# A change to a kernel

A Trainium2 kernel in Tile for eight cores. Each change is traced through the code before it is run; then its result is given, and at the end why.

## The inputs

From the reference program:

~~~python
kernel_name = 'mk_adaln_d1_jaxref_r8_4c51af'
~~~

The reference program's inputs, by name, type and shape, before any split over the cores:

~~~text
L0_attn_x: bfloat16 [1, 2048, 256]
L0_attn_in_proj_w: bfloat16 [1160, 256]
L0_attn_conv_w: bfloat16 [640, 4]
L0_attn_conv_b: bfloat16 [640]
L0_attn_dt_bias: bfloat16 [8]
L0_attn_A_log: bfloat16 [8]
L0_attn_D: bfloat16 [8]
L0_attn_norm_w: bfloat16 [512]
L0_attn_out_proj_w: bfloat16 [256, 512]
L0_ffn_router_w: bfloat16 [256, 64]
L0_ffn_router_bias: bfloat16 [64]
L0_ffn_wg: bfloat16 [64, 256, 64]
L0_ffn_wu: bfloat16 [64, 256, 64]
L0_ffn_wd: bfloat16 [64, 64, 256]
L0_ffn_swg: bfloat16 [2, 256, 256]
L0_ffn_swu: bfloat16 [2, 256, 256]
L0_ffn_swd: bfloat16 [2, 256, 256]
L0_c: bfloat16 [1, 256]
L0_wmod: bfloat16 [256, 1536]
~~~

## The kernel

This version passes the check below. Parts that the changes do not touch are left out, as marked.

~~~python
import contextlib
import numpy as np
import ml_dtypes
import concourse.bass as bass
from concourse import mybir
from concourse.libnrt import PhysicalAddress
from concourse.replica_groups import get_dma_mask_from_physical, logical_to_physical_core_id
BF = mybir.dt.bfloat16
F32 = mybir.dt.float32
ACT = mybir.ActivationFunctionType
ALU = mybir.AluOpType
NC8 = 8
ALL = [list(range(NC8))]
def input_shard_spec():
    return {}
def _tables():
    i = np.arange(128)
    ident = np.eye(128, dtype=np.float32)
    U = (i[:, None] > i[None, :]).astype(np.float32)
    V = (i[:, None] <= i[None, :]).astype(np.float32)
# ... lines 21 to 29 stand in the diff
    for r in range(NC8):
        core[r, :, 0] = float(r > 0)
        core[r, :, 1] = (jj < r)
        for k in range(NC8):
            core[r, k, 2:130] = ((jj < k) & (k < r))
    return cb, core
def kernel(tc, ins, outs):
    nc = tc.nc
    cb_np, core_np = _tables()
    cb_d = nc.inline_tensor(cb_np, name="k_cb")
    core_d = nc.inline_tensor(core_np, name="k_core")
    out = outs[0]
    x_d = ins["L0_attn_x"]
    pools = []
    def mkpool(**kw):
        p = tc.tile_pool(**kw)
        pools.append(p)
        return p.__enter__()
    cst = mkpool(name="cst", bufs=1)
    wk = mkpool(name="wk", bufs=1)
    act_pool = mkpool(name="actp", bufs=12)
    sg_pool = mkpool(name="sgp", bufs=3)
    ps = mkpool(name="ps", bufs=6, space=bass.MemoryType.PSUM)
    pa = mkpool(name="pa", bufs=1, space=bass.MemoryType.PSUM)
    dr = mkpool(name="dr", bufs=1, space=bass.MemoryType.DRAM)
    def psum(shape, dt=F32):
        return ps.tile(shape, dt, tag="b", name="psb")
    V = nc.vector
    S = nc.scalar
    G = nc.gpsimd
    T = nc.tensor
    def mm(o, l, r, start, stop):
        return T.matmul(o, l, r, start=start, stop=stop)
    SY = nc.sync
    BID = mybir.EngineType
    stack = contextlib.ExitStack()
    stack.enter_context(tc.manual_schedule(engines={BID.PE, BID.DVE, BID.Activation, BID.SP}))
    S.preload_act_table_set("natural_log_exp_and_others")
    cT = cst.tile([128, 2], BF, name="cT")
    S.dma_start(cT[:], ins["L0_c"][0, :].rearrange("(k p) -> p k", p=128))
    cw = cst.tile([128, 5, 4], BF, name="cw")
    S.dma_start(cw[:], ins["L0_attn_conv_w"][:, :].rearrange("(t p) k -> p t k", p=128))
    cbA = cst.tile([128, 192], BF, name="cbA")
    S.dma_start(cbA[:], cb_d[:, 0:192])
    ident = cbA[:, 0:128]
# ... lines 75 to 80 stand in the diff
    xt = wk.tile([128, 2, 256], BF, name="xt")
    SY.dma_start(xt[:], x_d[0, bass.ds(pid * 256, 256), :].rearrange("(t p) d -> p t d", p=128))
# ... lines 83 to 105 stand in the diff
    rw = cst.tile([128, 2, 64], BF, name="rw")
    SY.dma_start(rw[:], ins["L0_ffn_router_w"][:, :].rearrange("(p k) e -> p k e", k=2))
    swg = cst.tile([128, 2, 2, 256], BF, name="swg")
    SY.dma_start(swg[:], ins["L0_ffn_swg"][:, :, :].rearrange("s (p k) h -> p s k h", k=2))
    swu = cst.tile([128, 2, 2, 256], BF, name="swu")
# ... lines 111 to 124 stand in the diff
    for c in range(NCH):
        wgs.append(cst.tile([128, EC, 2, 64], BF, name=f"wg{c}"))
        wus.append(cst.tile([128, EC, 2, 64], BF, name=f"wu{c}"))
        wds.append(cst.tile([128, EC // 2, 256], BF, name=f"wd{c}"))
    def load_gu0(c):
        es = slice(c * EC, (c + 1) * EC)
        return [SY.dma_start(wgs[c][:], ins["L0_ffn_wg"][es, :, :].rearrange("e (p k) f -> p e k f", k=2))]
    def load_gu1(c):
        es = slice(c * EC, (c + 1) * EC)
        return [SY.dma_start(wus[c][:], ins["L0_ffn_wu"][es, :, :].rearrange("e (p k) f -> p e k f", k=2))]
    def load_gu(c):
        return load_gu0(c) + load_gu1(c)
    def load_d(c):
        es = slice(c * EC, (c + 1) * EC)
        return [SY.dma_start(wds[c][:], ins["L0_ffn_wd"][es, :, :].rearrange("(i a) f d -> (a f) i d", a=2))]
    acc = [pa.tile([128, 512], F32, name=f"acc{t}") for t in range(2)]
    warm = cst.tile([128, 512], BF, name="warm")
    V.memset(warm[:], 0.0)
# ... lines 143 to 154 stand in the diff
    V.reciprocal(csl[:, 2, :], csl[:, 1, :])
    cs = cst.tile([128, 2], BF, name="cs")
    V.tensor_mul(cs[:], csl[:, 2, :], cT[:])
    csb = cst.tile([128, 2, 128], BF, name="csb")
    md = cst.tile([128, 12], F32, name="md")
    mdp = cst.tile([128, 4], F32, name="mdp")
    def modmm(m, mps):
        sec = m // 2
        for k in range(2):
            if sec in (3, 4):
                l = wmod[:, k, sec * 256 + (m % 2):(sec + 1) * 256:2]
            else:
                l = wmod[:, k, m * 128:(m + 1) * 128]
            mm(mps[:, m:m + 1], l, cs[:, k:k + 1], k == 0, k == 1)
    dg = cst.tile([128, 4, 4, 128], BF, name="dg")
    dgx = cst.tile([128, 4, 192], BF, name="dgx")
    cwf = cst.tile([128, 5, 4], F32, name="cwf")
    def mkdg(eng, ft, k):
        o, i = (dg[:, ft, k, :], ident) if ft < 4 else (dgx[:, k, :], identx)
        if eng is S:
            S.mul(o, i, cwf[:, ft, k:k + 1])
        else:
            eng.tensor_scalar_mul(o, i, cwf[:, ft, k:k + 1])
    V.tensor_copy(cwf[:], cw[:])
    for k in range(4):
# ... lines 180 to 203 stand in the diff
    V.bn_aggr(ag1[:, 1, 0:2], st1[:, 1, :])
    V.bn_stats(st1[0:4, 2, :], xh[:])
    V.bn_aggr(ag1[0:4, 2, 0:2], st1[0:4, 2, :])
    S.activation(ag1[:, 0:2, 2], ag1[:, 0:2, 1], ACT.Ln, bias=epsb[:, 0:1])
    S.activation(ag1[:, 0:2, 3], ag1[:, 0:2, 2], ACT.Exp, scale=-0.5)
    S.activation(ag1[0:4, 2, 2:3], ag1[0:4, 2, 1:2], ACT.Ln, bias=epsb[0:4, 0:1])
    S.activation(ag1[0:4, 2, 3:4], ag1[0:4, 2, 2:3], ACT.Exp, scale=-0.5)
# ... lines 211 to 243 stand in the diff
        p = psum([128, 260])
        for kd in range(2):
            mm(p[:, 0:259], winT[:, kd, 512 + ft * 128:512 + (ft + 1) * 128], hT[:, kd, 1:260], kd == 0, kd == 1)
        up[ft] = p
    def uev(ft, eng):
        (S.copy if eng is S else V.tensor_copy)(ub[:, ft, 0:259], up[ft][:, 0:259])
# ... lines 250 to 280 stand in the diff
                mm(acc[t][:, ft * 128:(ft + 1) * 128], ub[:, ft, t * 128 + k:t * 128 + k + 128], dg[:, ft, k, :], False, k == 3 and ft == 3)
# ... lines 282 to 341 stand in the diff
        p = psum([128, 2, 256])
        for i in range(2):
            ft = i2 * 2 + i
            for kd in range(2):
                mm(p[:, i, :], winT[:, kd, ft * 128:(ft + 1) * 128], hT[:, kd, 4:260], kd == 0, kd == 1)
        sg_p.append(p)
    def silux(t, hf):
        c = slice(hf * 256, hf * 256 + 256)
        S.activation(xs[:, t, c], acc[t][:, c], ACT.Silu)
    def mkxd(t, hf):
# ... lines 352 to 361 stand in the diff
    mkxd(0, 0)
# ... lines 363 to 371 stand in the diff
            c = slice(hf * 256, hf * 256 + 256)
            mm(sp[:, c], Bs[:, t, :], xd[:, t, c], t == 1 and hf == 0, t == 0 and hf == 1)
    pBT = psum([64, 256], BF)
# ... lines 375 to 388 stand in the diff
        for d in ds:
            if len(stream) >= 3:
                gated(d, stream[-3].ins.name)
            if after is not None:
# ... lines 393 to 416 stand in the diff
    Gm = wk.tile([128, 384], BF, name="Gm")
# ... lines 418 to 433 stand in the diff
    M1 = wk.tile([128, 8, 128], BF, name="M1")
    sdo = wk.tile([128, 4, 256], BF, name="sdo")
    Cp = wk.tile([128, 4, 256], BF, name="Cp")
    for i2 in range(2):
        p = psum([128, 2, 256])
        for j in range(2):
            i = i2 * 2 + j
            for hh in range(2):
                q = slice(hh * 64, (hh + 1) * 64)
                h = 2 * i + hh
                mm(p[q, j, :], abf[:, 0, h:h + 1].to_broadcast([128, 64]), V1b, True, False)
                mm(p[q, j, 128:256], abf[:, 1, h:h + 1].to_broadcast([128, 64]), Vb, False, True)
        S.activation(sdo[:, i2 * 2:i2 * 2 + 2, :], p[:], ACT.Exp)
    for t in range(2):
        ts_ = slice(t * 128, (t + 1) * 128)
        G.tensor_mul(Cp[:, :, ts_], sdo[:, :, ts_], CT[:, ts_].unsqueeze(1).to_broadcast([128, 4, 128]))
    for hp in range(4):
        p = psum([128, 2, 256])
        for j in range(2):
            h = hp * 2 + j
            mm(p[:, j, :], aU[:, 0, h, :], V1b, True, False)
            mm(p[:, j, 128:256], abf[:, 1, h:h + 1].to_broadcast([128, 128]), Vb, False, True)
        S.activation(L0[:, hp * 2:hp * 2 + 2, :], p[:], ACT.Exp)
        if hp % 2:
            c = slice(hp * 2 - 2, hp * 2 + 2)
            V.tensor_mul(M0[:, c], L0[:, c], Gm[:, 0:256].unsqueeze(1).to_broadcast([128, 4, 256]))
    yps = [psum([128, 4, 128]) for _ in range(2)]
    sin_p = psum([128, 4, 64])
    sin = wk.tile([128, 4, 64], BF, name="sin")
    yf = wk.tile([128, 2, 4, 128], BF, name="yf")
    ysq = wk.tile([128, 2, 4, 128], BF, name="ysq")
    l1p = []
    for hq in range(2):
        p = psum([128, 4, 128])
        for j in range(4):
            mm(p[:, j, :], aU[:, 1, hq * 4 + j, :], Vb, True, True)
        S.activation(L1[:, hq * 4:hq * 4 + 4, :], p[:], ACT.Exp)
    for i in range(4):
# ... lines 472 to 478 stand in the diff
    woT = cst.tile([128, 4, 256], BF, name="woT")
    for t in range(2):
        for i in range(4):
            mm(yps[t][:, i, :], xD[:, t, i * 128:(i + 1) * 128], ident, i == 0, False)
    def ydiag(t, s_, m_):
        for i in range(4):
            for hh in range(2):
                h = i * 2 + hh
                mm(yps[t][hh * 64:(hh + 1) * 64, i, :], xdt[:, s_, h * 64:(h + 1) * 64], m_(h), False, False)
    def yoff(t):
        for i in range(4):
            for hh in range(2):
                q = slice(hh * 64, (hh + 1) * 64)
                mm(yps[t][q, i, :], sin[q, i, :], Cp[q, i, t * 128:(t + 1) * 128], False, i == 3)
    ydiag(0, 0, lambda h: M0[:, h, 0:128])
# ... lines 494 to 503 stand in the diff
            S.mul(woT[:, e2 * 2 + j, :], wop[e2][:, j, :], nwf[:, e2 * 2 + j:e2 * 2 + j + 1])
    for hq in range(2):
        c = slice(hq * 4, hq * 4 + 4)
        V.tensor_mul(M1[:, c], L1[:, c], Gm[:, 256:384].unsqueeze(1).to_broadcast([128, 4, 128]))
    V.tensor_mul(yf[:, 0], yps[0][:], sg[:, :, 0:128])
    V.tensor_mul(ysq[:, 0], yf[:, 0], yf[:, 0])
    ydiag(1, 0, lambda h: M0[:, h, 128:256])
    yoff_first = False
    ydiag(1, 1, lambda h: M1[:, h, :])
    yoff(1)
    V.tensor_mul(yf[:, 1], yps[1][:], sg[:, :, 128:256])
    V.tensor_mul(ysq[:, 1], yf[:, 1], yf[:, 1])
    z2 = wk.tile([128, 2, 256], BF, name="z2")
    rr = wk.tile([128, 2, 2], F32, name="rr")
    onec = onesb[:, 0:1]
    h2T = wk.tile([128, 2, 256], BF, name="h2T")
    st2 = wk.tile([128, 2, 6], F32, name="st2")
    ag2 = wk.tile([128, 2, 4], F32, name="ag2")
    x1 = wk.tile([128, 2, 256], F32, name="x1")
    op = [psum([128, 256]) for _ in range(2)]
    vps = [psum([128, 2]) for _ in range(2)]
    def vsum(t):
        for i in range(4):
            mm(vps[t][:, 0:1], ysq[:, t, i, :], onec, i == 0, i == 3)
    def oproj(t):
        for i in range(4):
            mm(op[t][:], yf[:, t, i, :], woT[:, i, :], i == 0, i == 3)
    def rstd(t):
        S.activation(rr[:, 0, t:t + 1], vps[t][:, 0:1], ACT.Ln, bias=epsb[:, 1:2], scale=1.0 / 512)
        S.activation(rr[:, 1, t:t + 1], rr[:, 0, t:t + 1], ACT.Exp, scale=-0.5)
    for t in range(2):
        oproj(t)
        vsum(t)
        rstd(t)
    for t in range(2):
        V.scalar_tensor_tensor(x1[:, t, :], op[t][:], rr[:, 1, t:t + 1], xt[:, t, :], ALU.mult, ALU.add)
        V.bn_stats(st2[:, t, :], x1[:, t, :])
        V.bn_aggr(ag2[:, t, 0:2], st2[:, t, :])
        S.activation(ag2[:, t, 2:3], ag2[:, t, 1:2], ACT.Ln, bias=epsb[:, 0:1])
        S.activation(ag2[:, t, 3:4], ag2[:, t, 2:3], ACT.Exp, scale=-0.5)
    V.tensor_copy(csb[:], cs[:].unsqueeze(2).to_broadcast([128, 2, 128]))
    for t in range(2):
        V.tensor_scalar(z2[:, t, :], x1[:, t, :], ag2[:, t, 0:1], ag2[:, t, 3:4], ALU.subtract, ALU.mult)
    dummy(5)
    h2p = [psum([128, 256], BF) for _ in range(2)]
    for t in range(2):
        for k in range(2):
            T.transpose(h2p[k][:, t * 128:(t + 1) * 128], z2[:, t, k::2], ident)
    V.tensor_scalar(h2T[:, 0, :], h2p[0][:], mdp[:, 2:3], md[:, 6:7], ALU.mult, ALU.add)
    h2ev = S.activation(h2T[:, 1, :], h2p[1][:], ACT.Identity, bias=md[:, 7:8], scale=mdp[:, 3:4])
    combT = wk.tile([64, 256], BF, name="combT")
    comb_d = dr.tile([64, 256], BF, name="comb_d")
    cbts = [wk.tile([128, 8, 256], BF, name=f"cbt{c}") for c in range(4)]
    lps = psum([128, 2, 64])
    for t in range(2):
        for k in range(2):
            mm(lps[:, t, :], h2T[:, k, t * 128:(t + 1) * 128], rw[:, k, :], k == 0, k == 1)
    NG = 18
    LAG = 8
    acts = {}
    pgu = {}
    def gu_mm(g):
        pg = psum([128, 2, 256])
        pu = psum([128, 2, 256])
        for (pp, sw, ws) in ((pg, swg, wgs), (pu, swu, wus)):
            for m in range(2):
                for k in range(2):
                    if g < 2:
                        l = sw[:, g, k, m * 128:(m + 1) * 128]
                        mm(pp[:, m, :], l, h2T[:, k, :], k == 0, k == 1)
                    else:
                        i = (g - 2) * 2 + m
                        c, r = divmod(i, EC // 2)
                        for a in range(2):
                            mm(pp[a * 64:(a + 1) * 64, m, :], ws[c][:, 2 * r + a, k, :], h2T[:, k, :], k == 0, k == 1)
        pgu[g] = (pg, pu)
    def gu_ew(g):
        pg, pu = pgu.pop(g)
        sgt = sg_pool.tile([128, 2, 256], BF, name="sgt")
        S.activation(sgt[:], pg[:], ACT.Silu)
# ... lines 584 to 586 left out
    def scale(g):
# ... lines 588 to 593 left out
    def down(g, ts):
        at = acts[g]
        for t in ts:
            for m in range(2):
                if g < 2:
                    r = swd[:, g * 2 + m, :]
# ... lines 600 to 603 left out
                mm(acc[t][:, 0:256], at[:, m, t * 128:(t + 1) * 128], r, g == 0 and m == 0, g == NG - 1 and m == 1)
# ... lines 605 to 608 left out
    for t in range(2):
        V.reduce_max(sm[t][:, 8:9], lps[:, t, :], axis=mybir.AxisListType.X)
        V.tensor_scalar_mul(sm[t][:, 9:10], sm[t][:, 8:9], -1.0)
    for t in range(2):
        S.activation(lb[t][:, 1, :], lps[:, t, :], ACT.Exp, bias=sm[t][:, 9:10])
    S.preload_act_table_set("silu_and_others")
    for t in range(2):
        V.tensor_add(lb[t][:, 0, :], lps[:, t, :], rb[:])
        V.max(sm[t][:, 0:8], lb[t][:, 0, :])
    for t in range(2):
        V.scalar_tensor_tensor(lb[t][:, 2, :], lb[t][:, 0, :], sm[t][:, 3:4], lb[t][:, 1, :], ALU.is_ge, ALU.mult, accum_out=sm[t][:, 10:11])
# ... lines 620 to 622 left out
    cps = psum([64, 256], BF)
    for t in range(2):
        T.transpose(cps[:, t * 128:(t + 1) * 128], cm[t][:], ident)
    V.tensor_copy(combT[:], cps[:])
    G.dma_start(comb_d[:], combT[:])
    cv = comb_d[:, :].rearrange("(i a) t -> a i t", a=2)
    for c in range(4):
        for a in range(2):
            G.dma_start(cbts[c][a * 64:(a + 1) * 64, :, :], cv[a, c * 8:(c + 1) * 8, :].unsqueeze(0).to_broadcast([64, 8, 256]))
    gu_ew(0)
    gu_ew(1)
    gb = cst.tile([128, 4, 256], F32, name="gb")
    gath = wk.tile([128, 2, 8, 256], BF, name="gath")
    for r in range(8):
        gated(G.memset(gath[:, :, r, :], 0.0), h2ev.ins.name)
    for b in range(1, NG // 2):
# ... lines 639 to 642 left out
        for g in dn:
            scale(g)
        if b == NG // 2 - 1:
            for g in range(NG - LAG, NG - LAG + 3):
                scale(g)
# ... lines 648 to 651 left out
        if b == 2:
            gps = psum([128, 256])
            for k in range(2):
                mm(gps[:], csb[:, k, :], wmod[:, k, 1280:1536], k == 0, k == 1)
            V.tensor_copy(gb[:, 3, :], gps[:])
        if b == 3:
            clampg(gb[:, 2, :], gb[:, 0, :], gb[:, 1, :], gb[:, 3, :])
    rest = range(NG - LAG, NG)
    for g in range(NG - LAG + 3, NG):
        scale(g)
# ... lines 662 to 664 left out
    def fin(t):
        V.tensor_mul(of[:, t, :], acc[t][:, 0:256], gb[:, 2, :])
# ... lines 667 to 673 left out
    with tc.collective(replica_groups=ALL, shared_outs=[gath[:]], sems=2) as c2:
        for t in range(2):
            s2 = c2.sems[t]
            for arm in tc.SwitchCoreId([mybir.EngineType.Pool], n=128):
# ... lines 678 to 687 left out
                else:
# ... lines 689 to 691 left out
                    c2.remote_dma(gath[:, t, r, :], o2[t][:], remote_sem=s2,
# ... lines 693 to 696 left out
    stack.close()
    for p in reversed(pools):
        p.__exit__(None, None, None)
~~~

## The check

Each version is built for the chip and then run in the instruction-level simulator with its race detector on. The run must end, and the outputs must be finite and agree with the reference within bounds. A version can fail by a data race, a semaphore race, a deadlock, NaN or inf, wrong values, a read of memory that it has not written, or a refusal by the build. The simulator fills memory that was never written with NaN and refuses most reads of bytes that still belong to an earlier tile. Tile gives a tile its slot at its first write; tiles of one tag take their slots in the order in which the code first writes them, while other ready work may be reordered; a deadlock over slots is found when the kernel is built.

## Change 1, to the kernel above

~~~diff
--- before.py
+++ after.py
@@ -21,9 +21,7 @@
     one = np.ones((128, 128), np.float32)
     dup = ident[:, 64:128]
     nhi = i % 16
-    m = np.arange(64)
-    dm = np.stack([(m[None, :] == (nhi * 4 + nlo)[:, None]) for nlo in range(4)], axis=1)
-    dm = dm.astype(np.float32).reshape(128, 256)
+    dm = (np.arange(16)[None, :] == nhi[:, None]).astype(np.float32)
     cb = np.concatenate([ident, dup, U, V, one, V, dm], axis=1).astype(ml_dtypes.bfloat16)
     core = np.zeros((NC8, 128, 130), np.float32)
     jj = i // 16
@@ -75,6 +73,7 @@
     identx = cbA[:, 0:192]
     wmod = cst.tile([128, 2, 1536], BF, name="wmod")
     wm_v = ins["L0_wmod"][:, :].rearrange("(k p) m -> p k m", p=128)
+    SY.dma_start(wmod[:, :, 0:512], wm_v[:, :, 0:512])
     win = cst.tile([128, 9, 256], BF, name="win")
     ipw = ins["L0_attn_in_proj_w"]
     pid = SY.partition_id()
@@ -83,23 +82,25 @@
     xh = wk.tile([4, 256], BF, name="xh")
     SY.dma_start(xh[:], x_d[0, bass.ds((pid * 256 + 2044) % 2048, 4), :])
     SY.dma_start(win[:, 4:9, :], ipw[512:1152, :].rearrange("(t p) d -> p t d", p=128))
-    SY.dma_start(wmod[:, :, 0:512], wm_v[:, :, 0:512])
+    wdtr = cst.tile([8, 256], BF, name="wdtr")
+    SY.dma_start(wdtr[:], ipw[1152:1160, :])
+    cbB = cst.tile([128, 528], BF, name="cbB")
+    SY.dma_start(cbB[:], cb_d[:, 192:720])
+    Ub = cbB[:, 0:128]
+    Vb = cbB[:, 128:256]
+    V1b = cbB[:, 128:384]
+    maskG = cbB[:, 128:512]
+    dm = cbB[:, 512:528]
+    onesb = cbB[:, 256:384]
+    SY.dma_start(win[:, 0:4, :], ipw[0:512, :].rearrange("(t p) d -> p t d", p=128))
     core = cst.tile([128, 130], F32, name="core")
     SY.dma_start(core[:], core_d[bass.ds(pid, 1), :, :].rearrange("a p c -> p (a c)"))
     flag = core[:, 0:1]
     valid = core[:, 1:2]
     sel = core[0:8, 2:130]
-    wdtr = cst.tile([8, 256], BF, name="wdtr")
-    SY.dma_start(wdtr[:], ipw[1152:1160, :])
-    cbB = cst.tile([128, 768], BF, name="cbB")
-    SY.dma_start(cbB[:], cb_d[:, 192:960])
-    Ub = cbB[:, 0:128]
-    Vb = cbB[:, 128:256]
-    V1b = cbB[:, 128:384]
-    maskG = cbB[:, 128:512]
-    dm = cbB[:, 512:768]
-    onesb = cbB[:, 256:384]
-    SY.dma_start(win[:, 0:4, :], ipw[0:512, :].rearrange("(t p) d -> p t d", p=128))
+    cbCb = cst.tile([128, 1], BF, name="cbCb")
+    for hh in range(2):
+        SY.dma_start(cbCb[hh * 64:(hh + 1) * 64, :], ins["L0_attn_conv_b"][576:640].unsqueeze(1))
     SY.dma_start(wmod[:, :, 512:1536], wm_v[:, :, 512:1536])
     wor = cst.tile([128, 2, 512], BF, name="wor")
     SY.dma_start(wor[:], ins["L0_attn_out_proj_w"][:, :].rearrange("(t p) e -> p t e", p=128))
@@ -111,14 +112,9 @@
     SY.dma_start(swu[:], ins["L0_ffn_swu"][:, :, :].rearrange("s (p k) h -> p s k h", k=2))
     hv = cst.tile([128, 3, 8], BF, name="hv")
     G.dma_start(hv[:, 1, :], ins["L0_attn_A_log"][:].partition_broadcast(128))
+    cbr = cst.tile([1, 640], BF, name="cbr")
+    G.dma_start(cbr[:], ins["L0_attn_conv_b"][:].unsqueeze(0))
     G.dma_start(hv[:, 0, :], ins["L0_attn_dt_bias"][:].partition_broadcast(128))
-    cbr = cst.tile([1, 704], BF, name="cbr")
-    G.dma_start(cbr[:, 0:640], ins["L0_attn_conv_b"][:].unsqueeze(0))
-    G.dma_start(hv[:, 2, :], ins["L0_attn_D"][:].partition_broadcast(128))
-    nwT = cst.tile([128, 4], BF, name="nwT")
-    G.dma_start(nwT[:], ins["L0_attn_norm_w"][:].rearrange("(t p) -> p t", p=128))
-    rb = cst.tile([128, 64], BF, name="rb")
-    G.dma_start(rb[:], ins["L0_ffn_router_bias"][:].partition_broadcast(128))
     NCH = 8
     EC = 64 // NCH
     wgs, wus, wds = [], [], []
@@ -143,12 +139,16 @@
     epsb = cst.tile([128, 2], F32, name="epsb")
     V.memset(epsb[:, 0:1], 1e-5)
     V.memset(epsb[:, 1:2], 1e-6)
+    onesf = cst.tile([128, 128], F32, name="onesf")
+    V.memset(onesf[:], 1.0)
+    lw = wk.tile([128, 8, 112], BF, name="lw")
+    V.memset(lw[:], 0.0)
     def dummy(n, cols=512):
         for _ in range(n):
             mm(acc[1][:, 0:cols], warm[:, 0:128], warm[:, 0:cols], True, True)
     def gated(d, name):
         tc.add_manual_dep(d.ins, name, mybir.DependencyInfo(mybir.DependencyClass.Sync, mybir.DependencyReason.DATA), reason="order")
-    dummy(10)
+    dummy(9)
     csl = cst.tile([128, 4, 2], F32, name="csl")
     S.activation(csl[:, 0, :], cT[:], ACT.Exp, scale=-1.0)
     V.tensor_scalar_add(csl[:, 1, :], csl[:, 0, :], 1.0)
@@ -180,24 +180,36 @@
         mkdg(V, 0, k)
     for k in range(4):
         mkdg(S, 1, k)
+    for ft in (2, 3):
+        for k in range(4):
+            mkdg(G, ft, k)
+    G.dma_start(hv[:, 2, :], ins["L0_attn_D"][:].partition_broadcast(128))
+    nwT = cst.tile([128, 4], BF, name="nwT")
+    G.dma_start(nwT[:], ins["L0_attn_norm_w"][:].rearrange("(t p) -> p t", p=128))
+    rb = cst.tile([128, 64], BF, name="rb")
+    G.dma_start(rb[:], ins["L0_ffn_router_bias"][:].partition_broadcast(128))
+    An = cst.tile([128, 8], F32, name="An")
+    S.activation(An[:], hv[:, 1, :], ACT.Exp)
     z = wk.tile([128, 2, 256], BF, name="z")
     zh = wk.tile([4, 256], BF, name="zh")
     st1 = wk.tile([128, 3, 6], F32, name="st1")
     ag1 = wk.tile([128, 3, 4], F32, name="ag1")
     winT = cst.tile([128, 2, 1160], BF, name="winT")
+    mps = psum([128, 12])
+    for m in range(4):
+        modmm(m, mps)
+    dummy(3)
     wtp = []
     for kd in range(2):
         p = psum([128, 640], BF)
         for j, t in enumerate(range(4, 9)):
             T.transpose(p[:, j * 128:(j + 1) * 128], win[:, t, kd * 128:(kd + 1) * 128], ident)
         wtp.append(p)
-    dummy(1)
     wdp = psum([128, 2, 8], BF)
     for kd in range(2):
         T.transpose(wdp[:, kd, :], wdtr[:, kd * 128:(kd + 1) * 128], ident[0:8, 0:8])
-    mps = psum([128, 12])
-    for m in range(4):
-        modmm(m, mps)
+    V.tensor_copy(md[:, 0:4], mps[:, 0:4])
+    V.tensor_scalar_add(mdp[:, 0:2], md[:, 2:4], 1.0)
     V.bn_stats(st1[:, 0, :], xt[:, 0, :])
     V.bn_stats(st1[:, 1, :], xt[:, 1, :])
     V.bn_aggr(ag1[:, 0, 0:2], st1[:, 0, :])
@@ -211,33 +223,28 @@
     for t in range(2):
         V.tensor_scalar(z[:, t, :], xt[:, t, :], ag1[:, t, 0:1], ag1[:, t, 3:4], ALU.subtract, ALU.mult)
     V.tensor_scalar(zh[:], xh[:], ag1[0:4, 2, 0:1], ag1[0:4, 2, 3:4], ALU.subtract, ALU.mult)
-    V.tensor_copy(md[:, 0:4], mps[:, 0:4])
-    V.tensor_scalar_add(mdp[:, 0:2], md[:, 2:4], 1.0)
     S.copy(winT[:, 0, 512:1152], wtp[0][:])
     V.tensor_copy(winT[:, :, 1152:1160], wdp[:])
     onesr = cbB[0:1, 256:384]
     hT = wk.tile([128, 2, 260], BF, name="hT")
     hp_ = [psum([128, 260], BF) for _ in range(2)]
     for t in range(2):
+        mm(acc[t][:], onesr, cbr[:, 0:512], True, False)
+    for t in range(2):
         for kd in range(2):
             T.transpose(hp_[kd][:, 4 + t * 128:4 + (t + 1) * 128], z[:, t, kd * 128:(kd + 1) * 128], ident)
     for kd in range(2):
         T.transpose(hp_[kd][:, 0:4], zh[:, kd * 128:(kd + 1) * 128], ident[0:4, 0:4])
-    for t in range(2):
-        mm(acc[t][:], onesr, cbr[:, 0:512], True, False)
     V.tensor_scalar(hT[:, 0, 0:260], hp_[0][:, 0:260], mdp[:, 0:1], md[:, 0:1], ALU.mult, ALU.add)
     S.activation(hT[:, 1, 0:260], hp_[1][:, 0:260], ACT.Identity, bias=md[:, 1:2], scale=mdp[:, 1:2])
     V.tensor_copy(winT[:, 1, 512:1152], wtp[1][:])
-    An = cst.tile([128, 8], F32, name="An")
-    S.activation(An[:], hv[:, 1, :], ACT.Exp)
-    for ft in (2, 3):
-        for k in (2, 3):
-            mkdg(G, ft, k)
-    G.tensor_copy(cbr[:, 640:704], cbr[:, 576:640])
+    Uf = cst.tile([128, 128], F32, name="Uf")
+    G.tensor_copy(Uf[:], Ub)
     dps = psum([128, 2, 8])
     for t in range(2):
         for kd in range(2):
-            mm(dps[:, t, :], hT[:, kd, 4 + t * 128:4 + (t + 1) * 128], winT[:, kd, 1152:1160], kd == 0, kd == 1)
+            mm(dps[:, t, :], hT[:, kd, 4 + t * 128:4 + (t + 1) * 128], winT[:, kd, 1152:1160], kd == 0, False)
+        mm(dps[:, t, :], onesr, hv[0:1, 0, :], False, True)
     ub = wk.tile([128, 5, 260], BF, name="ub")
     up = {}
     def umm(ft):
@@ -250,31 +257,23 @@
     for ft in range(5):
         umm(ft)
     dtw = wk.tile([128, 6, 2, 8], F32, name="dtw")
-    aE = wk.tile([128, 3, 8], F32, name="aE")
-    V.tensor_add(dtw[:, 0], dps[:], hv[:, 0, :].unsqueeze(1).to_broadcast([128, 2, 8]))
-    V.scalar_tensor_tensor(dtw[:, 1], dtw[:, 0], -1.0, dtw[:, 0], ALU.mult, ALU.min)
-    S.activation(dtw[:, 2], dtw[:, 1], ACT.Exp)
+    aE = wk.tile([128, 2, 8], F32, name="aE")
+    S.activation(dtw[:, 1], dps[:], ACT.Abs)
+    S.activation(dtw[:, 2], dtw[:, 1], ACT.Exp, scale=-1.0)
     S.activation(dtw[:, 3], dtw[:, 2], ACT.Ln, bias=1.0)
+    mkdg(V, 4, 0)
+    mkdg(V, 4, 1)
+    V.scalar_tensor_tensor(dtw[:, 4], dps[:], 0.0, dtw[:, 3], ALU.max, ALU.add)
+    V.scalar_tensor_tensor(aE[:, 1::-1, :], dtw[:, 4], -1.0, An[:].unsqueeze(1).to_broadcast([128, 2, 8]), ALU.mult, ALU.mult)
+    dt = dtw[:, 4]
+    abf = wk.tile([128, 2, 8], BF, name="abf")
+    V.tensor_copy(abf[:], aE[:, 1::-1, :])
     uev(0, S)
     uev(1, S)
-    mkdg(V, 2, 0)
-    mkdg(V, 2, 1)
-    V.scalar_tensor_tensor(dtw[:, 4], dtw[:, 0], 0.0, dtw[:, 3], ALU.max, ALU.add)
-    V.scalar_tensor_tensor(aE[:, 1::-1, :], dtw[:, 4], -1.0, An[:].unsqueeze(1).to_broadcast([128, 2, 8]), ALU.mult, ALU.mult)
-    dt = dtw[:, 4]
-    V.tensor_add(aE[:, 2, :], aE[:, 0, :], aE[:, 1, :])
-    aH = wk.tile([128, 2, 3, 8], BF, name="aH")
-    V.tensor_copy(aH[:, 0], aE[:])
-    V.tensor_sub(aH[:, 1], aE[:], aH[:, 0])
-    abf = aH[:, 0, 1::-1, :]
-    uev(2, S)
-    uev(3, S)
-    mkdg(V, 3, 0)
-    mkdg(V, 3, 1)
-    uev(4, V)
-    for k in range(4):
-        mkdg(V, 4, k)
-    G.tensor_scalar_mul(ub[:, :, 0:3], ub[:, :, 0:3], flag)
+    uev(2, V)
+    uev(3, V)
+    mkdg(V, 4, 2)
+    mkdg(V, 4, 3)
     def convx(t, fts):
         for ft in fts:
             for k in range(4):
@@ -282,60 +281,49 @@
     xs = wk.tile([128, 2, 512], BF, name="xs")
     xd = wk.tile([128, 2, 512], BF, name="xd")
     Bs = wk.tile([128, 2, 64], BF, name="Bs")
-    convx(1, (0, 1, 2, 3))
     eps_ = psum([128, 24])
-    for j in range(2):
-        aHf = aH[:, j].rearrange("p a h -> p (a h)")
-        mm(eps_[:, 0:16], Ub, aHf[:, 0:16], j == 0, False)
-        mm(eps_[:, 8:16], onesb, aHf[:, 0:8], False, False)
-        mm(eps_[:, 16:24], onesb, aHf[:, 16:24], False, j == 1)
+    aEf = aE[:].rearrange("p a h -> p (a h)")
+    mm(eps_[:, 0:16], Uf[:], aEf[:, 0:16], True, False)
+    mm(eps_[:, 8:16], onesf[:], aEf[:, 0:8], False, False)
+    mm(eps_[:, 16:24], onesf[:], aEf[:, 0:8], False, False)
+    mm(eps_[:, 16:24], onesf[:], aEf[:, 8:16], False, True)
     wE = wk.tile([128, 2, 2, 8], F32, name="wE")
     atot = wk.tile([1, 8], F32, name="atot")
     V.tensor_copy(atot[:], eps_[0:1, 16:24])
     S.activation(wE[:, 0], eps_[:, 0:16].rearrange("p (a h) -> p a h", a=2), ACT.Exp)
-    V.tensor_mul(wE[:, 1, 0], wE[:, 0, 1], dt[:, 0, :])
-    V.tensor_mul(wE[:, 1, 1], wE[:, 0, 0], dt[:, 1, :])
-    wgt = wE[:, 1]
     S.preload_act_table_set("silu_and_others")
-    aU = wk.tile([128, 2, 8, 128], BF, name="aU")
-    def mkaU(E, t):
-        E.tensor_mul(aU[:, t], Ub.unsqueeze(1).to_broadcast([128, 8, 128]), abf[:, t, :].unsqueeze(2).to_broadcast([128, 8, 128]))
-    mkaU(G, 0)
     recvA = wk.tile([8, 8], F32, name="recvA")
     with tc.collective(replica_groups=ALL, shared_outs=[recvA[:]], sems=1) as cc:
         (sA,) = cc.sems
         iA = cc.remote_dma_broadcast_einops(recvA[:], atot[:], remote_sem=sA, repeat="R p c -> S (R p) c")
         cc.wait_inc(sA, iA, acquire=[recvA[:]])
+    uev(4, V)
+    V.tensor_scalar_mul(ub[:, :, 0:3], ub[:, :, 0:3], flag)
+    V.tensor_mul(wE[:, 1, ::-1, :], wE[:, 0], dt[:, ::-1, :])
+    wgt = wE[:, 1]
+    aU = wk.tile([128, 2, 8, 128], BF, name="aU")
+    def mkaU(E, t):
+        E.tensor_mul(aU[:, t], Ub.unsqueeze(1).to_broadcast([128, 8, 128]), abf[:, t, :].unsqueeze(2).to_broadcast([128, 8, 128]))
+    mkaU(G, 0)
+    convx(1, (0, 1, 2, 3))
     pB = psum([128, 2, 64])
     for t in range(2):
         for k in range(4):
             mm(pB[:, t, :], ub[:, 4, t * 128 + k:t * 128 + k + 128], dgx[:, k, 0:64], k == 0, False)
         mm(pB[:, t, :], onesr, cbr[:, 512:576], False, True)
     convx(0, (0, 1, 2, 3))
-    mps2 = psum([128, 12])
-    for m in range(4, 10):
-        modmm(m, mps2)
     gate_p = []
     for kd in range(2):
         p = psum([128, 512], BF)
         for t in range(4):
             T.transpose(p[:, t * 128:(t + 1) * 128], win[:, t, kd * 128:(kd + 1) * 128], ident)
         gate_p.append(p)
-    V.tensor_copy(winT[:, 0, 0:512], gate_p[0][:])
-    V.tensor_copy(winT[:, 1, 0:512], gate_p[1][:])
-    V.tensor_copy(md[:, 4:10], mps2[:, 4:10])
-    V.tensor_scalar_add(mdp[:, 2:4], md[:, 8:10], 1.0)
-    ga = cst.tile([128, 3, 2], F32, name="ga")
-    def clampg(o, t0, t1, src):
-        V.tensor_scalar(t0, src, 0.0, 0.5, ALU.is_ge, ALU.subtract)
-        V.scalar_tensor_tensor(t1, src, -1.0, src, ALU.mult, ALU.max)
-        V.tensor_scalar(t1, t1, 0.25, 2.0, ALU.max, ALU.mult)
-        V.tensor_mul(o, t0, t1)
     pC = psum([128, 256])
-    mm(pC[:, 0:128], cbr[:, 576:704], onesr, True, False)
-    mm(pC[:, 128:256], cbr[:, 576:704], onesr, False, False)
     for k in range(4):
-        mm(pC[:], dgx[:, k, 64:192], ub[:, 4, k:k + 256], False, k == 3)
+        mm(pC[:], dgx[:, k, 64:192], ub[:, 4, k:k + 256], k == 0, k == 3)
+    mps2 = psum([128, 12])
+    for m in range(4, 10):
+        modmm(m, mps2)
     sg = wk.tile([128, 4, 256], BF, name="sg")
     sg_p = []
     for i2 in range(2):
@@ -352,10 +340,16 @@
         c = slice(hf * 256, hf * 256 + 256)
         V.tensor_mul(xd[:, t, c].rearrange("p (h q) -> p h q", h=4), xs[:, t, c].rearrange("p (h q) -> p h q", h=4),
                      wgt[:, t, hf * 4:hf * 4 + 4].unsqueeze(2).to_broadcast([128, 4, 64]))
+    cbC = cst.tile([128, 1], F32, name="cbC")
+    V.tensor_copy(cbC[:], cbCb[:])
+    dmv = cst.tile([128, 16], BF, name="dmv")
+    V.tensor_scalar_mul(dmv[:], dm, valid)
     silux(1, 0)
     silux(1, 1)
     mkxd(1, 0)
     mkxd(1, 1)
+    V.tensor_copy(winT[:, 0, 0:512], gate_p[0][:])
+    V.tensor_copy(winT[:, 1, 0:512], gate_p[1][:])
     S.activation(Bs[:], pB[:], ACT.Silu)
     silux(0, 0)
     silux(0, 1)
@@ -363,9 +357,16 @@
     mkxd(0, 1)
     CT = wk.tile([128, 256], BF, name="CT")
     BT = wk.tile([64, 256], BF, name="BT")
-    S.activation(CT[:], pC[:], ACT.Silu)
+    S.activation(CT[:], pC[:], ACT.Silu, bias=cbC[:, 0:1])
     for i2 in range(2):
         S.activation(sg[:, i2 * 2:i2 * 2 + 2, :], sg_p[i2][:], ACT.Silu)
+    S.preload_act_table_set("natural_log_exp_and_others")
+    xdt = wk.tile([128, 2, 512], BF, name="xdt")
+    xD = wk.tile([128, 2, 512], BF, name="xD")
+    def mkx(o, t, w):
+        G.tensor_mul(o[:, t, :].rearrange("p (h q) -> p h q", h=8), xs[:, t, :].rearrange("p (h q) -> p h q", h=8),
+                     w.unsqueeze(2).to_broadcast([128, 8, 64]))
+    mkx(xdt, 1, dt[:, 1, :])
     sp = psum([64, 512])
     for t in (1, 0):
         for hf in range(2):
@@ -375,14 +376,12 @@
     for t in range(2):
         T.transpose(pBT[:, t * 128:(t + 1) * 128], Bs[:, t, :], ident)
     st_sb = wk.tile([64, 512], BF, name="st_sb")
-    V.tensor_copy(st_sb[:, 256:512], sp[:, 256:512])
-    ev = S.copy(st_sb[:, 0:256], sp[:, 0:256])
+    ev = V.tensor_copy(st_sb[:], sp[:])
     recvS = wk.tile([128, 4, 512], BF, name="recvS")
     with tc.collective(replica_groups=ALL, shared_outs=[recvS[:]], sems=1) as cc:
         (sS,) = cc.sems
-        iS = cc.remote_dma_broadcast_einops(recvS[:], st_sb[:], remote_sem=sS, repeat="R (a b) c -> S (R a) b c", sizes={"a": 16})
+        iS = cc.remote_dma_broadcast_einops(recvS[:], st_sb[:], remote_sem=sS, repeat="R (b a) c -> S (R a) b c", sizes={"a": 16})
         cc.wait_inc(sS, iS, acquire=[recvS[:]])
-    S.preload_act_table_set("natural_log_exp_and_others")
     swd = cst.tile([128, 4, 256], BF, name="swd")
     stream = []
     def push(ds, after=None):
@@ -393,24 +392,28 @@
                 gated(d, after.ins.name)
                 after = None
             stream.append(d)
-    push(load_gu(0))
-    push(load_gu0(1))
-    push([SY.dma_start(swd[:], ins["L0_ffn_swd"][:, :, :].rearrange("s (q p) d -> p (s q) d", p=128))], ev)
-    push(load_gu1(1))
+    push(load_gu0(0))
+    push(load_gu1(0), ev)
+    push(load_gu(1))
+    push([SY.dma_start(swd[:], ins["L0_ffn_swd"][:, :, :].rearrange("s (q p) d -> p (s q) d", p=128))])
     for c in range(2, NCH):
         push(load_gu(c))
         push(load_d(c - 2))
     for c in range(NCH - 2, NCH):
         push(load_d(c))
     V.tensor_copy(BT[:], pBT[:])
+    V.tensor_copy(md[:, 4:10], mps2[:, 4:10])
+    V.tensor_scalar_add(mdp[:, 2:4], md[:, 8:10], 1.0)
+    ga = cst.tile([128, 3, 2], F32, name="ga")
+    def clampg(o, t0, t1, src):
+        V.tensor_scalar(t0, src, 0.0, 0.5, ALU.is_ge, ALU.subtract)
+        V.scalar_tensor_tensor(t1, src, -1.0, src, ALU.mult, ALU.max)
+        V.tensor_scalar(t1, t1, 0.25, 2.0, ALU.max, ALU.mult)
+        V.tensor_mul(o, t0, t1)
     mkaU(V, 1)
-    xdt = wk.tile([128, 2, 512], BF, name="xdt")
-    xD = wk.tile([128, 2, 512], BF, name="xD")
-    for t in (1, 0):
-        G.tensor_mul(xD[:, t, :].rearrange("p (h q) -> p h q", h=8), xs[:, t, :].rearrange("p (h q) -> p h q", h=8),
-                     hv[:, 2, :].unsqueeze(2).to_broadcast([128, 8, 64]))
-        G.tensor_mul(xdt[:, t, :].rearrange("p (h q) -> p h q", h=8), xs[:, t, :].rearrange("p (h q) -> p h q", h=8),
-                     dt[:, t, :].unsqueeze(2).to_broadcast([128, 8, 64]))
+    mkx(xdt, 0, dt[:, 0, :])
+    mkx(xD, 0, hv[:, 2, :])
+    mkx(xD, 1, hv[:, 2, :])
     gp = psum([128, 384])
     mm(gp[:, 0:256], BT[:, 0:128], CT[0:64, :], True, True)
     mm(gp[:, 256:384], BT[:, 128:256], CT[0:64, 128:256], True, True)
@@ -418,16 +421,13 @@
     V.tensor_mul(Gm[:], gp[:], maskG)
     wps = psum([128, 8])
     mm(wps[:], sel, recvA[:], True, True)
-    wx = wk.tile([128, 2, 8], F32, name="wx")
-    S.activation(wx[:, 0, :], wps[:], ACT.Exp)
+    wx = wk.tile([128, 8], F32, name="wx")
+    S.activation(wx[:], wps[:], ACT.Exp)
     clampg(ga[:, 2, :], ga[:, 0, :], ga[:, 1, :], md[:, 4:6])
-    wos = cst.tile([128, 2, 512], BF, name="wos")
+    dga = cst.tile([128, 2, 128], BF, name="dga")
     for kh in range(2):
-        V.tensor_scalar_mul(wos[:, kh, :], wor[:, kh, :], ga[:, 2, kh:kh + 1])
-    V.tensor_scalar_mul(wx[:, 1, :], wx[:, 0, :], valid)
-    lw = wk.tile([128, 8, 256], BF, name="lw")
-    for h in range(8):
-        V.tensor_scalar_mul(lw[:, h, :], dm, wx[:, 1, h:h + 1])
+        V.tensor_scalar_mul(dga[:, kh, :], ident, ga[:, 2, kh:kh + 1])
+    V.tensor_mul(lw[:, :, 48:64], dmv[:].unsqueeze(1).to_broadcast([128, 8, 16]), wx[:].unsqueeze(2).to_broadcast([128, 8, 16]))
     L0 = wk.tile([128, 8, 256], BF, name="L0")
     L1 = wk.tile([128, 8, 128], BF, name="L1")
     M0 = wk.tile([128, 8, 256], BF, name="M0")
@@ -472,7 +472,7 @@
         for b in range(4):
             for hh in range(2):
                 h = 2 * i + hh
-                mm(sin_p[hh * 64:hh * 64 + 64, i, :], lw[:, h, b * 64:(b + 1) * 64], recvS[:, b, h * 64:(h + 1) * 64], b == 0, b == 3)
+                mm(sin_p[hh * 64:hh * 64 + 64, i, :], lw[:, h, 48 - b * 16:112 - b * 16], recvS[:, b, h * 64:(h + 1) * 64], b == 0, b == 3)
     V.tensor_copy(sin[:], sin_p[:])
     nwf = cst.tile([128, 4], F32, name="nwf")
     G.tensor_copy(nwf[:], nwT[:])
@@ -494,10 +494,10 @@
     yoff(0)
     wop = []
     for e2 in range(2):
-        p = psum([128, 2, 256], BF)
+        p = psum([128, 2, 256])
         for j in range(2):
             for kh in range(2):
-                T.transpose(p[:, j, kh * 128:(kh + 1) * 128], wos[:, kh, (e2 * 2 + j) * 128:(e2 * 2 + j + 1) * 128], ident)
+                mm(p[:, j, kh * 128:(kh + 1) * 128], wor[:, kh, (e2 * 2 + j) * 128:(e2 * 2 + j + 1) * 128], dga[:, kh, :], j == 0 and kh == 0, j == 1 and kh == 1)
         wop.append(p)
     for e2 in range(2):
         for j in range(2):
~~~

### Trace

1. Hunks in order.
   - Tables: `dm` shrinks from 256 to 16 columns.
   - Loads: the first `wmod` part, `wdtr`, `cbB` and `core` move; `cbB` becomes [128, 528]; `cbCb` is new; `cbr` becomes [1, 640].
   - G loads of `hv[:, 2]`, `nwT`, `rb` move later.
   - `onesf` and a zeroed `lw` [128, 8, 112] are new; one dummy fewer.
   - `mkdg(G, ...)` covers ft 2 and 3; `mps` is written before `wtp`; `An` is earlier.
   - The bias matmuls into `acc` go before the z transposes; `Uf` is new; dt_bias is added in PSUM.
   - Softplus uses Abs; `aE` has two rows; `abf` is its own tile; evacuations move between S and V.
   - `eps_` goes to fp32; the `pC` bias moves into the activation; `mps2` follows `pC`.
   - `dmv`, `cbC`, `mkx` are new; `st_sb` has one V copy; the `recvS` layout is `(b a)`; weight pushes are regated.
   - `wos` becomes `dga`; `lw` is filled by one multiply; the `sin_p` slices shift; `wop` is fp32, from matmuls.

2. Do the table columns agree? `cb` is ident 0:128, dup 128:192, U 192:320, V 320:448, one 448:576, V 576:704, dm 704:720. `cb_d[:, 192:720]` is 528 wide. In `cbB`, U is 0:128, V 128:256, one 256:384, V 384:512, dm 512:528. Every view matches, and `nlo` and `m` are no longer named in the printed table lines.

3. Is the `recvS` layout matched by `lw`? The new pattern puts state row b*16+a of rank R at partition R*16+a, block b. `dmv` has its one at column a, with a = p%16, stored at `lw[..., 48+a]`. The slice `48 - b*16 : 112 - b*16` maps output column m to index 48-16b+m, so the one falls at m = 16b+a. For b=0 the slice is 48:112, for b=1 32:96, for b=3 0:64, all inside 112. Columns outside 48:64 come from `V.memset(lw[:], 0.0)`. The algebra is exact, and `valid` times `wx` is still applied.

4. Can the broadcast carry `(b a)`? The Trainium skill's DMA page warns that an SBUF-side pattern whose non-leading dim steps whole partitions is mis-addressed. With `(a b)` the source collapses to 64 consecutive partitions. With `(b a)`, walked in destination order, it is a by one partition and b by sixteen, which does not collapse. Whether `remote_dma_broadcast_einops` splits this into four transfers per rank, each of 16 source partitions to 16 destination partitions, is not visible. The returned `iS` feeds `wait_inc`, so a changed transfer count stays consistent. This place remains open.

5. PSUM slots, tag "b", six of them. First writes are `mps, wtp0, wtp1, wdp, hp0, hp1`: six.
   - `dps` is the seventh and needs `mps`, whose last reader is `V.tensor_copy(md[:, 0:4], ...)`. That now stands before the bn work and depends only on `mps`.
   - Five `up` tiles take the slots of wtp0, wtp1, wdp, hp0, hp1. Their readers on S and V precede any use of `up`.
   - `eps_` needs `dps`, read by Abs on S and the max/add on V. Both precede every V or S instruction that waits on `eps_`.
   - `pB, gate0, gate1, pC` take up0 to up3; `uev(0..3)` stand before the `eps_` readers.
   - `mps2` takes up4. `uev(4, V)` is behind the `atot` copy, which needs only the earlier `eps_` matmuls.

6. Later slots. `sg0` takes the slot of `eps_`. Its matmuls need `winT[:, :, 0:512]`, copied on V after `mkxd(1,1)`, which waits on silux of `acc[1]`; convx(1) is earlier on PE. `sg1` takes a gate slot, `sp` and `pBT` the other gate and pB. `gp` needs `pC` (read by `CT`) or a later release, and `BT` from V after `st_sb`. `mps2` is read on V after `BT`. No reader stands behind a write that needs its slot, so no cycle closes.

7. Are the fp32 `eps_` sums right? `aE[:, 1::-1, :]` puts t=1 in row 0 and t=0 in row 1. The first matmul starts the bank on 0:16; `onesf` adds the t=1 total to 8:16. Columns 16:24 have clear bits after that start, so the first write overwrites and the second adds. That equals the former sum. `Uf` is written by G from `Ub`, `onesf` by V, both before first use. Both operands are fp32, as in the `wps` matmul.

8. Does `wE` keep its crossing? `wE[:, 1, ::-1, :]` gets `wE[:, 0]` times `dt[:, ::-1, :]`: out[1] = wE0[0]*dt1 and out[0] = wE0[1]*dt0, the two removed lines. `abf[:, 0]` is t=0, as before.

9. Softplus: max(x,0)+ln(1+exp(-|x|)), with `scale=-1.0` after Abs; the ScalarE page lists abs as filler in every set. dt_bias enters through `onesr` [1,128] and `hv[0:1, 0, :]`, K=1. The second t's start clears bits only; t=0's group is already complete, so its data stays.

10. Is C's bias complete? `cbCb` fills partitions 0:64 and 64:128 from conv_b[576:640], matching the ident/dup halves of `dgx[:, k, 64:192]`. `cbC` is converted on V before `S.activation(CT...)`. `pC` starts at k==0 over all 256 columns. All four `dgx` taps are written before `pB`.

11. Bias into `acc`: `dummy(3)` precedes it on PE, and convx accumulates afterwards with start False. The next printed dummy, `dummy(5)`, comes after silux. convx(0) reads `ub` columns 0:3 after V's flag multiply, and `uev(4)` precedes that multiply on V.

12. Out-projection: out[m,n] = sum over p of wor[p,m]*dga[p,n] = wor[n,m]*ga[n], the transpose of the removed `wos`. [128, 2, 256] fp32 is 2048 bytes, one bank. The single start clears it; the other three writes overwrite clear bits.

13. Activation sets: Exp of `wE`, load silu, silux, `Bs`, `CT`, `sg`, then natural_log, then `wx` Exp. No Exp falls in the silu window.

14. Gating: `push(load_gu1(0), ev)` waits on the V copy of `sp`; nothing that copy needs comes from later SY loads. G's `mkx(xdt, 1, ...)` reads `xs[:, 1]` after both silux(1). SBUF shrinks: `lw` 4096 to 1792, `wos` 2048 to `dga` 512, `cbB` by 480, against 1024 for `onesf` and `Uf`.

15. Weighing: slots, sums, layouts and table sets close. The riskiest new access is the non-collapsing source of the `recvS` broadcast; its index algebra is closed by `lw[:, h, 48 - b * 16:112 - b * 16]`, but its lowering is unseen. If that fails, wrong values or a refusal would come first. A pass is the likelier forecast.

Verdict before the run: it passes the check (chance of passing: 81 in 100).

### Result

The version read memory that it had not written, or went out of bounds.

~~~text
concourse.bass_interp.WorkerFailure: Worker process crashed during simulation: 1 (exit code 1), 2 (exit code 1), 3 (exit code 1), 4 (exit code 1), 5 (exit code 1), 6 (exit code 1), 7 (exit code 1), 8 (exit code 1)
Worker 1 raised RuntimeError: Attempt to read data for sbuf tensor winT_241 (id: 66) accessed memory that's uninitialized
(The other workers' errors are in this exception's `raised`, and on stderr.)
~~~

## Trying a fix

Worker 1's message says that a read of SBUF tensor `winT_241` (id 66) met unwritten memory. `winT[:, :, 0:512]` is filled only by the two `V.tensor_copy` lines from `gate_p`. Change 1 moved them below `mkxd(1, 1)`, but left the `sg_p` loop above them. The loop's matmuls read `winT[:, kd, ft * 128:(ft + 1) * 128]` for ft 0 to 3, exactly columns 0:512. Tile takes dependencies from code order, so these reads wait for no copy; instead the later copies wait for the reads. Step 6 assumed the opposite order. A repair must place both copies before the loop in the code. Moving the loop below them keeps the change's Vector order and, since no TensorE instruction lies between, its TensorE order. The other printed moves show no read ahead of its only write.

~~~diff
--- before.py
+++ after.py
@@ -327,11 +327,4 @@
     sg = wk.tile([128, 4, 256], BF, name="sg")
     sg_p = []
-    for i2 in range(2):
-        p = psum([128, 2, 256])
-        for i in range(2):
-            ft = i2 * 2 + i
-            for kd in range(2):
-                mm(p[:, i, :], winT[:, kd, ft * 128:(ft + 1) * 128], hT[:, kd, 4:260], kd == 0, kd == 1)
-        sg_p.append(p)
     def silux(t, hf):
         c = slice(hf * 256, hf * 256 + 256)
@@ -351,4 +344,11 @@
     V.tensor_copy(winT[:, 0, 0:512], gate_p[0][:])
     V.tensor_copy(winT[:, 1, 0:512], gate_p[1][:])
+    for i2 in range(2):
+        p = psum([128, 2, 256])
+        for i in range(2):
+            ft = i2 * 2 + i
+            for kd in range(2):
+                mm(p[:, i, :], winT[:, kd, ft * 128:(ft + 1) * 128], hT[:, kd, 4:260], kd == 0, kd == 1)
+        sg_p.append(p)
     S.activation(Bs[:], pB[:], ACT.Silu)
     silux(0, 0)
~~~

The `sg_p` matmuls now wait for both copies. The copies wait on `gate_p` and, through Vector order, on `mkxd(1, 1)` and convx(1), all earlier on TensorE, so no cycle forms. PSUM first writes keep their order. No space is added. The first run passed the build; what remains is a fault hidden behind the read, foremost in the `(b a)` broadcast of `recvS`. Chance of passing: 83 in 100.

The patched version passed the check.

The pass confirms that code order was the fault and that the `(b a)` broadcast holds in this check; the patched version was not run on a chip. The patch cures the fault and adds no order beyond the producers' own. The gate matmuls now wait for copies that stand behind `mkxd(1, 1)` on VectorE. Both copies could instead go back directly after the `gate_p` loop, at the cost of the change's new place for them.

## Why change 1 failed

Tile builds dependencies from the access history as code is traced. A read traced before its write gets no edge from that write; the later write must wait for the read. Before the change, both copies stood right after the `gate_p` loop, ahead of the gate matmuls. A chip is harmed too (not run): TensorE would multiply whatever SBUF held there, and the gate `sg` would be wrong.

The trace in hindsight. Step 6 went wrong. It says of `sg0`: "Its matmuls need `winT[:, :, 0:512]`, copied on V after `mkxd(1,1)`", and treats that need as an edge that makes TensorE wait. It noticed where the copies stand but did not compare that place with the matmul loop, which comes before `silux` is even defined. Its "`sg1` takes a gate slot" rests on the same assumption: as traced, the copy that frees a gate slot had to wait for the reads of `winT` by the `sg1` matmuls, so that choice would have closed a cycle, and the build found none. The diff shows the copies removed from above the loop and added below it, so the fault was visible.

Step 15's "slots, sums, layouts and table sets close" left out producers. Its riskiest place, the `recvS` broadcast, stands unchanged in the patched version, so that worry was not a fault in this check. Step 1's "one dummy fewer" counts only `dummy(10)` becoming `dummy(9)`; with `dummy(1)` removed and `dummy(3)` added, the dummies that the diff touches go from 11 to 12, which has no part in this failure.

To carry over. When a change moves a tile's write down past other blocks, compare the printed position of each reader with the write's new position: under Tile, a read traced before its write gets no dependency on it and sees the old or unwritten bytes.
